# A change to a kernel

A Trainium2 kernel in raw Bass. Each change is traced through the code before it is run; then its result is given, and at the end why.

## The inputs

From the reference program:

~~~python
kernel_name = 'mk_sandwich_d2_jaxref_r8_529ce3'
~~~

The reference program's inputs, by name, type and shape:

~~~text
L0_attn_x: float32 [2, 1024, 128]
L0_attn_w_rms_mix: float32 [128]
L0_attn_w_rms_ffn: float32 [128]
L0_attn_Wg: float32 [128, 128]
L0_attn_bg: float32 [128]
L0_attn_Wv: float32 [128, 128]
L0_attn_bv: float32 [128]
L0_attn_Wd: float32 [128, 128]
L0_attn_bd: float32 [128]
L0_attn_W_gate: float32 [128, 384]
L0_attn_W_up: float32 [128, 384]
L0_attn_W_out: float32 [384, 128]
L0_ffn_Wqkv: float32 [6, 128, 3072]
L0_ffn_q_scale: float32 [6, 64]
L0_ffn_k_scale: float32 [6, 64]
L0_ffn_Wo: float32 [6, 1024, 128]
L0_ffn_ln_g: float32 [6, 128]
L0_ffn_ln_b: float32 [6, 128]
L0_ffn_W1: float32 [6, 128, 682]
L0_ffn_b1: float32 [6, 682]
L0_ffn_W2: float32 [6, 341, 128]
L0_ffn_b2: float32 [6, 128]
L1_attn_W_qkv: float32 [384, 128]
L1_attn_W_out: float32 [128, 128]
L1_ffn_gate_w: float32 [128, 8]
L1_ffn_Wg: float32 [8, 128, 256]
L1_ffn_Wu: float32 [8, 128, 256]
L1_ffn_Wd: float32 [8, 256, 128]
~~~

## The kernel

This version passes the check below. Parts that the changes do not touch are left out, as marked.

~~~python
import concourse.bass as bass
import numpy as np
from concourse import mybir
from contextlib import ExitStack
F32 = mybir.dt.float32
BF16 = mybir.dt.bfloat16
ALU = mybir.AluOpType
ACT = mybir.ActivationFunctionType
AX = mybir.AxisListType
P = 128
B, S, D = 2, 1024, 128
NT = S // P
HALF = 512
NH = S // HALF
DEPTH, HEADS, DH, WIN = 6, 16, 64, 32
PAIRS = HEADS // 2
CH = 4
CB = NT // CH
# ... lines 19 to 22 left out
NE, EI, TOPK = 8, 256, 128
# ... lines 24 to 26 left out
LAYERS = 6
class Flow:
    def __init__(self, ctx, nc, name):
        self.sem = ctx.enter_context(nc.semaphore(name))
        self.used = 0
    def take(self, n=1):
        self.used += n
        return self.used
    def peek(self, n):
        return self.used + n
# ... lines 37 to 40 left out
def mixed_layers_kernel(nc, a, out, stages):
    ctx = ExitStack()
    with ctx:
        def sb(name, shape, dt=F32):
            return ctx.enter_context(nc.sbuf_tensor(name, shape, dt))
        def flow(name):
            return Flow(ctx, nc, name)
        X = sb("X", [P, B * NT, D])
        XT = sb("XT", [P, B, S])
        XN = sb("XN", [P, S])
        YT = sb("YT", [P, S])
        NTOK = sb("NTOK", [P, NT, D])
        XS = sb("XS", [P, S])
        XS1 = sb("XS1", [P, S])
        ident = sb("ident", [P, P])
        identb = sb("identb", [P, P], BF16)
        bandmask = sb("bandmask", [P, 2, 2, 2 * WIN], BF16)
# ... lines 58 to 64 left out
        WQ = sb("WQ", [P, PAIRS * 384])
        WO = sb("WO", [P, PAIRS, D])
# ... lines 67 to 72 left out
        COSL = sb("COSL", [P, NT, 256])
        SINL = sb("SINL", [P, NT, 256])
# ... lines 75 to 77 left out
        XB = sb("XB", [P, CH, 512])
        VS = sb("VS", [P, CH, CB, P])
        SQ = sb("SQ", [P, 2, 8, DH])
        N2 = sb("N2", [P, 2, 8])
        RN = sb("RN", [P, 2, 8])
        R1 = sb("R1", [P, CB, 256])
        R1B = sb("R1B", [P, CB, 256])
        R2 = sb("R2", [P, CB, 256])
        RR = sb("RR", [P, CB, 256])
        QK = sb("QK", [P, 2, CB, 2, P])
        NMX = sb("NMX", [P, 4])
        PB = sb("PB", [P, 2, 4, 2 * WIN])
        PSUMS = sb("PSUMS", [P, 2, 4])
        RO = sb("RO", [P, 2, 4])
# ... lines 92 to 94 left out
        PS = ctx.enter_context(nc.psum_tensor("PS", [P, 8, HALF], F32))
# ... lines 96 to 104 left out
        WOA = BIG[:, 1152:1152 + FA].rearrange("p (j n) -> p j n", j=3)
        PA = BIG[:, 1536:1541]
        bandmask_f32 = BIG[:, 7168:7168 + 3 * KW].rearrange("p (m k) -> p m k", m=3)
        with nc.Block() as block:
# ... lines 109 to 121 left out
            def _(act):
                act.wait_ge(mask_loaded, 16)
                for g in range(4):
                    rows, keys = slice(WIN * g, WIN * g + WIN), slice(WIN * g, WIN * g + 2 * WIN)
# ... lines 126 to 141 left out
        to_tokens = flow("tile_transposed_to_tokens")
# ... lines 143 to 149 left out
        def norm(tokens=None, features=None, rms=False, eps=1e-5, dst=None, scale=None, bias=None,
                 residual=None):
            src = tokens if tokens is not None else (lambda t: bank_tiles(0, t))
            with nc.Block() as block:
# ... lines 154 to 169 left out
                def _(dve):
                    def statistics(tiles):
# ... lines 172 to 179 left out
                        cols = slice(tiles[0], tiles[0] + 4)
                        if rms:
# ... lines 182 to 184 left out
                            nc.vector.scalar_tensor_tensor(ve[:, cols], ms[:, cols], eps, mv[:, cols, 1],
                                                           ALU.add, ALU.add).then_inc(var_in.sem, 1)
# ... lines 187 to 189 left out
                    def normalise(tiles):
                        dve.wait_ge(rstd_in.sem, rstd_in.take())
                        done = ntok_in if dst is not None else res_in
                        for t in tiles:
                            if rms:
                                nc.vector.tensor_scalar(NTOK[:, t, :], src(t), rstd[:, t:t + 1], None,
                                                        ALU.mult).then_inc(done.sem, 1)
# ... lines 197 to 210 left out
                def _(pool):
                    for h in range(NH):
                        cols = slice(4 * h, 4 * h + 4)
# ... lines 214 to 231 left out
        if "A" in stages:
# ... lines 233 to 247 left out
            with nc.Fori(0, B) as b:
                norm(tokens=x_tiles(b), dst=XS[:, :])
                norm(features=XS, rms=True, eps=1e-6, dst=XN[:, :], scale=PA[:, 0:1])
                with nc.Block() as block:
# ... lines 252 to 259 left out
                    def _(act):
                        for h in range(NH):
                            cols = slice(h * HALF, (h + 1) * HALF)
# ... lines 263 to 269 left out
                    def _(dve):
                        for h in range(NH):
                            cols = slice(h * HALF, (h + 1) * HALF)
# ... lines 273 to 276 left out
                            nc.vector.tensor_scalar(SCA[:, cols], SCA[:, cols], 0.998, 0.001,
                                                    ALU.mult, ALU.add).then_inc(scan_in.sem, 1)
# ... lines 279 to 286 left out
                with nc.Block() as block:
                    @block.tensor
                    def _(pe):
                        for h in range(NH):
                            cols = slice(h * HALF, (h + 1) * HALF)
                            for j in range(3):
                                i = 3 * h + j
                                if i >= 2:
                                    pe.wait_ge(hidden_in.sem, hidden_in.peek(i - 1))
# ... lines 296 to 301 left out
                        for h in range(NH):
                            pe.wait_ge(hidden_in.sem, hidden_in.take(3))
                            for j in range(3):
                                mm = nc.tensor.matmul(PS[:, 4 + h, :], WOA[:, j, :],
                                                      HT[:, j, h * HALF:(h + 1) * HALF],
                                                      start=j == 0, stop=j == 2)
                            mm.then_inc(ffn_in.sem, 1)
# ... lines 309 to 317 left out
                    def _(dve):
                        for i in range(3 * NH):
                            h, j = i // 3, i % 3
                            dve.wait_ge(gates_act.sem, gates_act.take())
                            nc.vector.tensor_tensor(GSA[i % 2], PS[:, 2 * (i % 2), :], SGA[:, i % 2, :],
                                                    ALU.mult).then_inc(silu_in.sem, 1)
                            dve.wait_ge(ups_in.sem, ups_in.take())
                            dve.wait_ge(silu_in.sem, silu_in.take())
                            nc.vector.tensor_tensor(HT[:, j, h * HALF:(h + 1) * HALF], GSA[i % 2],
                                                    PS[:, 2 * (i % 2) + 1, :], ALU.mult)\
                                .then_inc(hidden_in.sem, 1)
                        for h in range(NH):
                            dve.wait_ge(ffn_in.sem, ffn_in.take())
                            nc.vector.tensor_tensor(YT[:, h * HALF:(h + 1) * HALF], PS[:, 4 + h, :],
                                                    X1[:, h * HALF:(h + 1) * HALF], ALU.add)
# ... lines 333 to 335 left out
        if "B" in stages:
            XSb = (XS, XS1)
            XBf = XB[:, :, :].rearrange("p c n -> p (c n)")
            VX = XB[:, :, 0:256].rearrange("p c (j n) -> p c j n", j=CB)
            COSk, SINk, R1k = (COSL, COSL1), (SINL, SINL1), (R1, R1B)
            SINs = [t[:, :, :].rearrange("p t (g v d) -> p t g v d", v=2, d=DH // 2) for t in SINk]
            R2s = R2[:, :, :].rearrange("p j (g v d) -> p j g v d", v=2, d=DH // 2)
            RRg = RR[:, :, :].rearrange("p j (g d) -> p (j g) d", d=DH)
            QKg = [QK[:, k, :, :, :].rearrange("p j k (h d) -> p (j k h) d", d=DH) for k in range(2)]
            SLOT = PAIRS * CH
            SLOTS = LAYERS * B
            TOTAL = SLOTS * SLOT
            PQ, TQ, SC, PX, PO = PS[:, 0:2, :], PS[:, 2, :], PS[:, 3:5, :], PS[:, 5, :], PS[:, 6:8, :]
            wq_dma = flow("wqkv_of_pair_dma")
            wq_in = flow("wqkv_of_pair_ready")
            layer_dma = flow("layer_weights_dma")
            layer_pe = flow("layer_weights_ready_for_pe")
            layer_act = flow("layer_weights_ready_for_act")
            layer_dve = flow("layer_weights_ready_for_dve")
            qks_dma = flow("qk_scales_dma")
            qks_in = flow("qk_scales_ready")
            qks_free = flow("qk_scales_used")
            table_in = flow("rotary_tables_scaled")
# ... lines 359 to 365 stand in the diff
            qkt_ps = flow("qk_transposed_in_psum")
# ... lines 367 to 374 stand in the diff
            vp_in = flow("values_and_transposed_probabilities_copied")
            v_in = flow("values_of_chunk_ready")
            vs_dma = flow("shifted_values_dma")
            vs_in = flow("shifted_values_ready")
            o_ps = flow("attention_out_in_psum")
            o_free = flow("attention_out_copied")
            x_in = flow("attention_residual_added")
            x_in_dve = flow("attention_residual_written")
            shift_in = flow("shifted_half_ready")
            xn_in = flow("normalised_half_ready")
            wo_in = flow("projected_half_in_psum")
# ... lines 386 to 391 left out
            xs_in = flow("shifted_layer_output_ready")
# ... lines 393 to 408 left out
            def make_tables(vec, l):
                for k, (dst, src) in enumerate(((COSk[l % 2], COS0), (SINk[l % 2], SIN0))):
                    vec.tensor_tensor(dst[:, :, :], src[:, :, :],
                                      QKS[:, k, :].unsqueeze(1).to_broadcast([P, NT, 256]), ALU.mult)\
                        .then_inc(table_in.sem, 1)
# ... lines 414 to 423 left out
            def there(m):
                return 0 <= m < TOTAL
            def where(m):
                return m // SLOT // B, m // SLOT % B, m % SLOT // CH, m % CH
# ... lines 428 to 435 left out
            WOUT, TOKS, FEAT, DOWN = (6, 7), (2, 5), (6, 7), (5, 3)
            def tokens_of(h):
                return [(t, PS[:, TOKS[h], (t % 4) * P:(t % 4 + 1) * P]) for t in range(4 * h, 4 * h + 4)]
            with nc.Block() as block:
                @block.sync
                def _(sp):
# ... lines 442 to 452 left out
                    sp.sem_inc(wq_in.sem, PAIRS)
                    sp.sem_inc(xs_in.sem, 4)
                    for g in range(-1, TOTAL + 3):
                        l, b, pair, c = where(g + 1)
                        loading = there(g) and where(g)[1] == B - 1 and g % CH == CH - 1 and where(g)[0] + 1 < LAYERS
                        if loading:
                            sp.wait_ge(wq_dma.sem, wq_dma.take(16))
                            sp.sem_inc(wq_in.sem, 1)
                        if there(g + 1):
                            sp.wait_ge(v_in.sem, v_in.take())
                            sp.dma_start(VS[WIN:P, c, :, :], VX[0:P - WIN, c, :, :]).then_inc(vs_dma.sem, 16)
# ... lines 464 to 466 left out
                            else:
                                o = (c - 1) * 512 + P
                                last = XBf[P - WIN:P, o:o + 768].rearrange("p (j n) -> p j n", j=2)
                                sp.dma_start(VS[0:WIN, c, :, :], last[:, :, 0:P]).then_inc(vs_dma.sem, 16)
                            sp.wait_ge(vs_dma.sem, vs_dma.take(32))
                            sp.sem_inc(vs_in.sem, 1)
                            if b == B - 1 and c == CH - 1 and l + 1 < LAYERS:
                                cols = slice(pair * 384, (pair + 1) * 384)
                                sp.dma_start(WQ[:, cols], a["wqkv"][l + 1, :, cols]).then_inc(wq_dma.sem, 16)
                        if g % (B * SLOT) == 6 and 1 <= g // (B * SLOT) < LAYERS - 1:
                            sp.wait_ge(qks_free.sem, qks_free.take())
                            load_scales(g // (B * SLOT) + 1)
                        if g % (B * SLOT) == 12:
                            sp.wait_ge(layer_dma.sem, layer_dma.take(4 * 16))
                            for f in (layer_pe, layer_act, layer_dve):
                                sp.sem_inc(f.sem, 1)
                            if g // (B * SLOT) < LAYERS - 1:
                                sp.wait_ge(qks_dma.sem, qks_dma.take(16))
                                sp.sem_inc(qks_in.sem, 1)
                        ffn = feed_forward_at(g)
                        if ffn and ffn[1] == B - 1 and ffn[0] + 1 < LAYERS:
                            sp.wait_ge(ffn_sp.sem, ffn_sp.take())
                            load_layer(ffn[0] + 1)
                    for f in (wq_dma, v_in, vs_dma, qks_free, layer_dma, qks_dma, ffn_sp):
                        f.settle(sp)
                @block.tensor
                def _(pe):
                    def feed_forward(l, b, g):
                        def project(h, heads):
                            for hp in heads:
                                mm = nc.tensor.matmul(PS[:, WOUT[h], :], WO[:, hp, :],
                                                      OTS[:, hp, h * HALF:(h + 1) * HALF],
                                                      start=hp == 0, stop=hp == PAIRS - 1)
                            if hp == PAIRS - 1:
                                mm.then_inc(wo_in.sem, 1)
                        def to_token_major(h):
# ... lines 503 to 505 left out
                            tr.then_inc(to_tokens.sem, 1)
                        def to_feature_major(h):
                            for t in range(4):
                                pe.wait_ge(ntok_in.sem, ntok_in.take())
                                tr = nc.tensor.transpose(PS[:, FEAT[h], t * P:(t + 1) * P],
                                                         NTOK[:, 4 * h + t, :], ident[:, :])
                            tr.then_inc(nfeat_in.sem, 1)
# ... lines 513 to 519 stand in the diff
                            if i >= 2:
                                used = i - 1 if i < 4 else i - 4
                                pe.wait_ge(gelu_free.sem, gelu_free.peek(used))
                            gate, up = GU[i % 2]
                            nc.tensor.matmul(gate[0:w, :], W1[:, FI + j * P:FI + j * P + w],
                                             XN[:, cols], start=True, stop=True).then_inc(gate_in.sem, 1)
                            nc.tensor.matmul(up[0:w, :], W1[:, j * P:j * P + w],
                                             XN[:, cols], start=True, stop=True).then_inc(up_in.sem, 1)
                        def down(h):
                            pe.wait_ge(gelu_free.sem, gelu_free.take(3))
                            for j, w in enumerate(FJ):
                                mm = nc.tensor.matmul(PS[:, DOWN[h], :], W2[0:w, j, :],
                                                      HB[0:w, j, h * HALF:(h + 1) * HALF],
                                                      start=j == 0, stop=j == 2)
                            mm.then_inc(wo_in.sem, 1)
# ... lines 535 to 550 left out
                        down(1)
                    def step(g):
                        values, probs, ffn = there(g + 1), there(g - 2), feed_forward_at(g)
                        if there(g):
                            pe.wait_ge(qk_in.sem, qk_in.take())
                            for k in range(2):
                                for j in range(CB):
# ... lines 558 to 565 stand in the diff
                            for h in range(2):
                                last = nc.tensor.transpose(
                                    PX[:, 256 + h * P:256 + (h + 1) * P],
                                    PB[:, g % 2, 2 * h:2 * h + 2, :].rearrange("p t k -> p (t k)"),
                                    ident[:, :])
                        if values:
                            l, b, pair, c = where(g + 1)
                            for j in range(CB):
                                t0 = (CB * c + j) * P
                                last = nc.tensor.matmul(PX[:, j * P:(j + 1) * P], XSb[b][:, t0:t0 + P],
                                                        WQ[:, pair * 384 + 256:(pair + 1) * 384],
                                                        start=True, stop=True)
                        if values or probs:
# ... lines 579 to 596 stand in the diff
                                        rows = slice(DH * h, DH * h + DH)
                                        t0 = window_start(c, w, t)
                                        mm = nc.tensor.matmul(
                                            SC[WIN * w:WIN * w + WIN, h, DH * t:DH * t + DH],
                                            QKT[rows, 0, WIN + t0:2 * WIN + t0],
# ... lines 602 to 651 stand in the diff
                def _(act):
                    def feed_forward(l, b):
                        def shift(h):
                            act.wait_ge(x_in.sem, x_in.take())
                            first = 1 if h == 0 else 0
                            nc.scalar.activation(
                                YT[D // 2:P, h * HALF + first:(h + 1) * HALF],
                                XT[D // 2:P, b, h * HALF - 1 + first:(h + 1) * HALF - 1],
                                ACT.Copy).then_inc(shift_in.sem, 1)
# ... lines 661 to 670 left out
                        def shift_out(h):
                            act.wait_ge(xo_in.sem, xo_in.take())
                            first = 1 if h == 0 else 0
                            nc.scalar.activation(
                                XSb[b][D // 2:P, h * HALF + first:(h + 1) * HALF],
                                XT[D // 2:P, b, h * HALF - 1 + first:(h + 1) * HALF - 1],
                                ACT.Copy).then_inc(xs_in.sem, 1)
# ... lines 678 to 683 left out
                            gelu(i)
                        affine(1)
                        for i in range(3, 6):
                            gelu(i)
                        if l + 1 < LAYERS:
                            for h in range(NH):
# ... lines 690 to 710 stand in the diff
                            nc.scalar.activation(
                                OTS[:, pair, c * CB * P:(c + 1) * CB * P]
# ... lines 713 to 718 stand in the diff
                                for t in range(2):
                                    u = 2 * h + t
                                    ex = nc.scalar.activation(PB[:, g % 2, u, :],
# ... lines 722 to 728 stand in the diff
                        step(g)
                    for f in (proj_in, qkt_ps, vp_ps, o_ps, nmx_in, layer_act, x_in, nfeat_in, gate_in, xo_in):
                        f.settle(act)
                @block.vector
                def _(dve):
                    def feed_forward(l, b):
                        def residual(h):
                            dve.wait_ge(wo_in.sem, wo_in.take())
                            cols = slice(h * HALF, (h + 1) * HALF)
                            nc.vector.tensor_tensor(XT[:, b, cols], XT[:, b, cols], PS[:, WOUT[h], :], ALU.add)\
                                .then_inc(x_in_dve.sem, 1)
                            dve.wait_ge(x_in_dve.sem, x_in_dve.take())
                            dve.sem_inc(x_in.sem, 1)
                            nc.vector.tensor_copy(YT[0:D // 2, cols], XT[0:D // 2, b, cols])\
                                .then_inc(shift_in.sem, 1)
                        def statistics(h):
                            dve.wait_ge(to_tokens.sem, to_tokens.take())
# ... lines 746 to 751 left out
                            nc.vector.tensor_scalar(ve[:, 4 * h:4 * h + 4], mv[:, 4 * h:4 * h + 4, 1],
                                                    1e-5, None, ALU.add).then_inc(var_in.sem, 1)
                        def normalise(h):
                            dve.wait_ge(rstd_in.sem, rstd_in.take())
                            for t, tile in tokens_of(h):
                                nc.vector.tensor_scalar(NTOK[:, t, :], tile, mv[:, t, 0:1],
                                                        rstd[:, t:t + 1], ALU.subtract, ALU.mult)\
                                    .then_inc(ntok_in.sem, 1)
                        def gated(i):
# ... lines 761 to 763 left out
                            nc.vector.scalar_tensor_tensor(
                                HB[0:w, j, h * HALF:(h + 1) * HALF], GU[i % 2][1][0:w, :],
                                PL[0:w, 2 + j:3 + j], GL[i % 2][0:w, :], ALU.add, ALU.mult)\
                                .then_inc(gelu_free.sem, 1)
                        def add_out(h):
                            dve.wait_ge(wo_in.sem, wo_in.take())
                            cols = slice(h * HALF, (h + 1) * HALF)
                            nc.vector.scalar_tensor_tensor(XT[:, b, cols], PS[:, DOWN[h], :], PL[:, 8:9],
                                                           XT[:, b, cols], ALU.add, ALU.add)\
                                .then_inc(xo_dve.sem, 1)
                            dve.wait_ge(xo_dve.sem, xo_dve.take())
                            if l + 1 < LAYERS:
                                dve.sem_inc(xo_in.sem, 1)
                            if h == NH - 1:
                                dve.sem_inc(ffn_pe.sem, 1)
                                if b == B - 1 and l + 1 < LAYERS:
                                    dve.sem_inc(ffn_sp.sem, 1)
                            if l + 1 < LAYERS:
                                nc.vector.tensor_copy(XSb[b][0:D // 2, cols], XT[0:D // 2, b, cols])\
                                    .then_inc(xs_in.sem, 1)
                        if b == 0:
                            dve.wait_ge(layer_dve.sem, layer_dve.take())
# ... lines 786 to 791 left out
                        gated(1)
                        normalise(1)
                        for i in range(2, 4):
                            gated(i)
                        add_out(0)
                        gated(4)
# ... lines 798 to 855 stand in the diff
                def _(pool):
                    def feed_forward(l, b):
                        for h in range(NH):
                            pool.wait_ge(var_in.sem, var_in.take())
                            nc.gpsimd.tensor_tensor(rstd[:, 4 * h:4 * h + 4], ve[:, 4 * h:4 * h + 4],
                                                    minus_half[:, 0:4], ALU.pow).then_inc(rstd_in.sem, 1)
                        if b == 0 and l + 1 < LAYERS:
                            pool.wait_ge(qks_in.sem, qks_in.take())
                            make_tables(nc.gpsimd, l + 1)
# ... lines 865 to 872 stand in the diff
                            nc.gpsimd.tensor_tensor(RN[:, g % 2, :], N2[:, g % 2, :], minus_half[:, :],
                                                    ALU.pow)
                        if feed_forward_at(g):
                            feed_forward(*feed_forward_at(g))
                    for g in range(-3, TOTAL + 3):
                        step(g)
                    for f in (rot_in, n2_in, var_in, qks_in):
                        f.settle(pool)
            with nc.Fori(0, B) as b:
                with nc.Block() as block:
                    @block.scalar
                    def _(act):
                        nc.scalar.activation(YT[:, :], XT[:, :, :].rearrange("p b s -> p (b s)")
                                             [:, bass.ds(b * S, S)], ACT.Copy)
                norm(features=YT, residual=x_batch(b))
        if "C" in stages:
            WC = BIG[:, 0:384]
# ... lines 890 to 905 left out
            CMASK = SQ[:, 0, :, :].rearrange("p g d -> p (g d)").rearrange("p (j n) -> p j n", n=P)
            VM = [r[:, :, :].rearrange("p a b -> p (a b)").rearrange("p (j n) -> p j n", n=P)
# ... lines 908 to 953 left out
            with nc.Fori(0, B) as b:
                norm(tokens=x_tiles(b), dst=XN[:, :])
                with nc.Block() as block:
                    @block.tensor
                    def _(pe):
                        for h in range(NH):
                            mm = nc.tensor.matmul(PS[:, h, :], WC[:, 256:384], XN[:, h * HALF:(h + 1) * HALF],
                                                  start=True, stop=True)
                        mm.then_inc(k_ps.sem, 1)
                        for t in range(NT):
                            if t >= 2:
                                pe.wait_ge(qv_free.sem, qv_free.peek(t - 1))
# ... lines 966 to 997 left out
                    def _(dve):
# ... lines 999 to 1003 left out
                        nc.vector.tensor_reduce(qh, SQ8, AX.X, ALU.max).then_inc(qs_in.sem, 1)
# ... lines 1005 to 1013 left out
                        nc.vector.tensor_tensor_scan(ZR, ONES, KE, 0.0, ALU.mult, ALU.add).then_inc(z_in.sem, 1)
# ... lines 1015 to 1028 left out
                        nc.vector.tensor_scalar(XS[:, :], ZR, 1e-9, None, ALU.add).then_inc(z_in.sem, 1)
# ... lines 1030 to 1039 left out
                with nc.Block() as block:
                    @block.tensor
                    def _(pe):
                        for t in range(NT + 1):
# ... lines 1044 to 1046 left out
                            for pair in range(2):
                                if 0 <= t - 1 < NT:
                                    pe.wait_ge(a_in.sem, a_in.take())
                                if t < NT:
                                    for g in (2 * pair, 2 * pair + 1):
                                        mm = nc.tensor.matmul(
# ... lines 1053 to 1056 left out
                            if 0 <= t - 1 < NT:
# ... lines 1058 to 1062 left out
                                for j in range(4):
                                    for g in range(4):
                                        rows = slice(32 * g, 32 * g + 32)
                                        mm = nc.tensor.matmul(PS[rows, 5, 0:P], VM[(t - 1) % 2][:, j, rows],
# ... lines 1067 to 1153 left out
        if "D" in stages:
            WGU = BIG[:, 0:NE * 2 * EI]
            WD = BIG[:, 4096:4096 + NE * 2 * D]
            GW = BIG[:, 6144:6144 + NE]
# ... lines 1158 to 1171 left out
            ONEHOT_T = COSL[:, 4:8, :].rearrange("p a b -> p (a b)")
# ... lines 1173 to 1176 left out
            SGD, GSD, HD, HTD = SQ[:, 0, 0:4, :].rearrange("p a b -> p (a b)"), R1[:, 0, :], \
# ... lines 1178 to 1219 left out
            with nc.Fori(0, B) as b:
                norm(tokens=x_tiles(b), dst=XN[:, :])
                with nc.Block() as block:
                    @block.tensor
                    def _(pe):
                        for t in range(NT):
                            mm = nc.tensor.matmul(PS[:, 0, NE * t:NE * t + NE], XN[:, t * P:(t + 1) * P], GW,
# ... lines 1227 to 1296 left out
            with nc.Fori(0, B) as b:
# ... lines 1298 to 1321 left out
                with nc.Block() as block:
                    @block.tensor
                    def _(pe):
                        def step(n, i):
                            now, coming = 0 <= n, 0 <= n + 1 < NE
                            if coming:
                                pe.wait_ge(hot_in.sem, hot_in.take())
                                for t in range(NT):
                                    mm = nc.tensor.matmul(
# ... lines 1331 to 1512 left out
~~~

## The check

Each version is built for the chip and then run in the instruction-level simulator with its race detector on. The run must end, and the outputs must be finite and agree with the reference within bounds. A version can fail by a data race, a semaphore race, a deadlock, NaN or inf, wrong values, a read of memory that it has not written, or a refusal by the build. The simulator fills memory that was never written with NaN and refuses most reads of bytes that still belong to an earlier tile.

## Change 1, to the kernel above

~~~diff
--- before.py
+++ after.py
@@ -359,7 +359,6 @@
             proj_in = flow("qkv_in_psum")
             rot_in = flow("rotation_products_ready")
             sq_in = flow("squares_ready")
-            pq_free = flow("qkv_banks_read")
             n2_in = flow("square_norms_ready")
             rr_in = flow("rotated_and_rnorm_ready")
             qk_in = flow("rotated_scaled_ready")
@@ -367,8 +366,7 @@
             qkt_in = flow("qk_feature_major_ready")
             sc_in = flow("head_scores_in_psum")
             nmx_in = flow("head_max_ready")
-            p_in = flow("probabilities_ready")
-            sc_free = flow("score_banks_read")
+            sc_free = flow("probabilities_ready_and_score_banks_read")
             ro_in = flow("softmax_sums_inverted")
             pn_in = flow("probabilities_normalised")
             vp_ps = flow("values_and_transposed_probabilities_in_psum")
@@ -513,7 +511,7 @@
                         def gate_and_up(i):
                             h, j = i // 3, i % 3
                             cols, w = slice(h * HALF, (h + 1) * HALF), FJ[j]
-                            if i == 0 and g + 3 < TOTAL:
+                            if i == 0 and there(g):
                                 pe.wait_ge(sc_free.sem, sc_free.peek(1))
                             if j == 0:
                                 pe.wait_ge(xn_in.sem, xn_in.take())
@@ -558,8 +556,52 @@
                                     tr = nc.tensor.transpose(TQ[:, (2 * k + j) * P:(2 * k + j + 1) * P],
                                                              QK[:, g % 2, j, k, :], ident[:, :])
                             tr.then_inc(qkt_ps.sem, 1)
+                        if there(g + 3):
+                            l, b, pair, c = where(g + 3)
+                            if g + 3 > 1:
+                                pe.wait_ge(rot_in.sem, g + 2)
+                            if g + 3 > 0 and (g + 3) % SLOT == 0:
+                                pe.wait_ge(xs_in.sem, xs_in.take(4))
+                            if b == 0 and c == 0:
+                                pe.wait_ge(wq_in.sem, wq_in.take())
+                            for j in range(CB):
+                                t0 = (CB * c + j) * P
+                                mm = nc.tensor.matmul(PQ[:, (g + 3) % 2, j * 256:(j + 1) * 256],
+                                                      XSb[b][:, t0:t0 + P],
+                                                      WQ[:, pair * 384:pair * 384 + 256],
+                                                      start=True, stop=True)
+                            mm.then_inc(proj_in.sem, 1)
+                        if there(g) or there(g - 3):
+                            pe.wait_ge(vp_in.sem, vp_in.take())
+                        if there(g):
+                            pe.sem_inc(v_in.sem, 1)
+                        if there(g - 3):
+                            c = (g - 3) % CH
+                            if g - 3 > 0:
+                                pe.wait_ge(o_free.sem, o_free.take())
+                            for w in range(4):
+                                for t in range(2):
+                                    for h in range(2):
+                                        keys = slice(2 * WIN * t, 2 * WIN * t + 2 * WIN)
+                                        vals = VX if w % 2 else VS
+                                        cols = 256 + P * h + WIN * w
+                                        mm = nc.tensor.matmul(
+                                            PO[DH * h:DH * h + DH, t, WIN * w:WIN * w + WIN],
+                                            vals[keys, c, w // 2, DH * h:DH * h + DH],
+                                            XB[keys, g % CH, cols:cols + WIN],
+                                            start=True, stop=True)
+                            mm.then_inc(o_ps.sem, 1)
                         if feed_forward_at(g - 1):
                             pe.wait_ge(ffn_pe.sem, ffn_pe.take())
+                        if there(g):
+                            c = g % CH
+                            if g > 0:
+                                pe.wait_ge(sc_free.sem, sc_free.take())
+                            for h in range(2):
+                                nc.tensor.matmul(
+                                    SC[:, h, 0:P], identb[:, :],
+                                    bandmask[:, 0 if c == 0 else 1, :, :].rearrange("p t k -> p (t k)"),
+                                    start=True, stop=False)
                         if probs:
                             pe.wait_ge(vs_in.sem, vs_in.take())
                             pe.wait_ge(pn_in.sem, pn_in.take())
@@ -579,18 +621,7 @@
                             last.then_inc(vp_ps.sem, 1)
                         if there(g):
                             c = g % CH
-                            masks_early = g > 0 and g + 2 < TOTAL
-                            if masks_early:
-                                pe.wait_ge(sc_free.sem, sc_free.take())
-                            else:
-                                pe.wait_ge(qkt_in.sem, qkt_in.take())
-                            for h in range(2):
-                                nc.tensor.matmul(
-                                    SC[:, h, 0:P], identb[:, :],
-                                    bandmask[:, 0 if c == 0 else 1, :, :].rearrange("p t k -> p (t k)"),
-                                    start=True, stop=False)
-                            if masks_early:
-                                pe.wait_ge(qkt_in.sem, qkt_in.take())
+                            pe.wait_ge(qkt_in.sem, qkt_in.take())
                             for t in range(2):
                                 for w in range(4):
                                     for h in range(2):
@@ -602,50 +633,19 @@
                                             QKT[rows, 1, t0:t0 + 2 * WIN],
                                             start=False, stop=t == 1)
                             mm.then_inc(sc_in.sem, 1)
-                        if there(g + 3):
-                            l, b, pair, c = where(g + 3)
-                            if g + 3 > 1:
-                                pe.wait_ge(pq_free.sem, pq_free.take())
-                            if g + 3 > 0 and (g + 3) % SLOT == 0:
-                                pe.wait_ge(xs_in.sem, xs_in.take(4))
-                            if b == 0 and c == 0:
-                                pe.wait_ge(wq_in.sem, wq_in.take())
-                            for j in range(CB):
-                                t0 = (CB * c + j) * P
-                                mm = nc.tensor.matmul(PQ[:, (g + 3) % 2, j * 256:(j + 1) * 256],
-                                                      XSb[b][:, t0:t0 + P],
-                                                      WQ[:, pair * 384:pair * 384 + 256],
-                                                      start=True, stop=True)
-                            mm.then_inc(proj_in.sem, 1)
-                        if values or probs:
-                            pe.wait_ge(vp_in.sem, vp_in.take())
-                        if values:
-                            pe.sem_inc(v_in.sem, 1)
-                        if probs and g - 2 > 0 or ffn:
-                            pe.wait_ge(o_free.sem, o_free.take())
                         if ffn:
+                            if values or probs:
+                                pe.wait_ge(vp_in.sem, vp_in.peek(1))
+                            pe.wait_ge(o_free.sem, o_free.peek(1))
                             feed_forward(*ffn, g)
-                        if probs:
-                            c = (g - 2) % CH
-                            for w in range(4):
-                                for t in range(2):
-                                    for h in range(2):
-                                        keys = slice(2 * WIN * t, 2 * WIN * t + 2 * WIN)
-                                        vals = VX if w % 2 else VS
-                                        cols = 256 + P * h + WIN * w
-                                        mm = nc.tensor.matmul(
-                                            PO[DH * h:DH * h + DH, t, WIN * w:WIN * w + WIN],
-                                            vals[keys, c, w // 2, DH * h:DH * h + DH],
-                                            XB[keys, (g + 1) % CH, cols:cols + WIN],
-                                            start=True, stop=True)
-                            mm.then_inc(o_ps.sem, 1)
                     def settle():
-                        for f in (qk_in, vs_in, pn_in, sc_free, qkt_in, pq_free, xs_in, wq_in, vp_in, o_free,
+                        for f in (qk_in, vs_in, pn_in, sc_free, qkt_in, xs_in, wq_in, vp_in, o_free,
                                   layer_pe, shift_in, ntok_in, xn_in, gelu_free, ffn_pe):
                             f.settle(pe)
                     for g in range(-3, TOTAL + 3):
                         step(g)
-                    pe.wait_ge(pq_free.sem, pq_free.take(2))
+                    pe.wait_ge(sc_free.sem, sc_free.take())
+                    pe.wait_ge(o_free.sem, o_free.take())
                     pe.wait_ge(ffn_pe.sem, ffn_pe.take())
                     settle()
                 @block.scalar
@@ -690,21 +690,12 @@
                                 shift_out(h)
                     def step(g):
                         values, probs = there(g + 1), there(g - 2)
-                        if there(g + 2):
-                            act.wait_ge(proj_in.sem, proj_in.take())
-                            nc.scalar.activation(SQ[:, g % 2, :, :].rearrange("p g d -> p (g d)"),
-                                                 PQ[:, g % 2, :], ACT.Square).then_inc(sq_in.sem, 1)
                         if there(g):
                             c = g % CH
                             act.wait_ge(qkt_ps.sem, qkt_ps.take())
                             nc.scalar.activation(
                                 QKT[:, :, WIN + c * CB * P:WIN + (c + 1) * CB * P],
                                 TQ.rearrange("p (k s) -> p k s", k=2), ACT.Copy).then_inc(qkt_in.sem, 1)
-                        if values or probs:
-                            cols = slice(0 if values else 256, 512 if probs else 256)
-                            act.wait_ge(vp_ps.sem, vp_ps.take())
-                            nc.scalar.activation(XB[:, (g + 1) % CH, cols], PX[:, cols], ACT.Copy)\
-                                .then_inc(vp_in.sem, 1)
                         if there(g - 3):
                             l, b, pair, c = where(g - 3)
                             act.wait_ge(o_ps.sem, o_ps.take())
@@ -713,6 +704,15 @@
                                 .rearrange("p (j t q) -> p t j q", j=CB, t=2),
                                 PO[:, :, 0:P].rearrange("p t (j q) -> p t j q", j=CB), ACT.Copy)\
                                 .then_inc(o_free.sem, 1)
+                        if there(g + 3):
+                            act.wait_ge(proj_in.sem, proj_in.take())
+                            nc.scalar.activation(SQ[:, (g + 3) % 2, :, :].rearrange("p g d -> p (g d)"),
+                                                 PQ[:, (g + 3) % 2, :], ACT.Square).then_inc(sq_in.sem, 1)
+                        if values or probs:
+                            cols = slice(0 if values else 256, 512 if probs else 256)
+                            act.wait_ge(vp_ps.sem, vp_ps.take())
+                            nc.scalar.activation(XB[:, (g + 1) % CH, cols], PX[:, cols], ACT.Copy)\
+                                .then_inc(vp_in.sem, 1)
                         if there(g):
                             act.wait_ge(nmx_in.sem, nmx_in.take())
                             for h in range(2):
@@ -722,7 +722,7 @@
                                                               SC[:, h, DH * t:DH * t + DH], ACT.Exp,
                                                               bias=NMX[:, u:u + 1],
                                                               accum_out=PSUMS[:, g % 2, u:u + 1])
-                            ex.then_inc(sc_free.sem if g + 3 < TOTAL else p_in.sem, 1)
+                            ex.then_inc(sc_free.sem, 1)
                         if feed_forward_at(g):
                             feed_forward(*feed_forward_at(g))
                     for g in range(-3, TOTAL + 3):
@@ -798,58 +798,55 @@
                         gated(5)
                         add_out(1)
                     def step(g):
-                        if there(g):
+                        if there(g + 2):
+                            l, b, pair, c = where(g + 2)
+                            t = slice(CB * c, CB * c + CB)
+                            qk = PQ[:, g % 2, :].rearrange("p (j n) -> p j n", j=CB)
+                            qk5 = qk.rearrange("p j (g v d) -> p j g v d", v=2, d=DH // 2)
+                            dve.wait_ge(sq_in.sem, sq_in.take())
+                            nc.vector.tensor_reduce(N2[:, g % 2, :], SQ[:, g % 2, :, :], AX.X, ALU.add)\
+                                .then_inc(n2_in.sem, 1)
+                            if (g + 2) % (B * SLOT) == 0:
+                                dve.wait_ge(table_in.sem, table_in.take(2))
+                                if 0 < l < LAYERS - 1:
+                                    dve.sem_inc(qks_free.sem, 1)
+                            nc.vector.tensor_tensor(R1k[g % 2][:, :, :], qk, COSk[l % 2][:, t, :], ALU.mult)
+                        if there(g - 2):
+                            k = g % 2
+                            dve.wait_ge(ro_in.sem, ro_in.take())
+                            nc.vector.tensor_tensor(
+                                PB[:, k, :, :], PB[:, k, :, :],
+                                RO[:, k, :].unsqueeze(2).to_broadcast([P, 4, 2 * WIN]), ALU.mult)\
+                                .then_inc(pn_in.sem, 1)
+                        if there(g + 1):
                             dve.wait_ge(rr_in.sem, rr_in.take())
-                            nc.vector.scalar_tensor_tensor(QKg[g % 2], RN[:, g % 2, :].unsqueeze(2)
-                                                           .to_broadcast([P, 8, DH]), 1e12, RRg,
-                                                           ALU.min, ALU.mult)\
-                                .then_inc(qk_in.sem, 1)
-                        if there(g + 1):
-                            l, b, pair, c = where(g + 1)
-                            t = slice(CB * c, CB * c + CB)
-                            qk5 = PQ[:, (g + 1) % 2, :].rearrange("p (j g v d) -> p j g v d", j=CB, v=2,
-                                                                  d=DH // 2)
+                        if there(g + 2):
                             nc.vector.tensor_tensor(
                                 R2s[:, :, :, :, :].rearrange("p j g v d -> p (j g) v d"),
                                 qk5[:, :, :, ::-1, :].rearrange("p j g v d -> p (j g) v d"),
                                 SINs[l % 2][:, t, :, :, :].rearrange("p j g v d -> p (j g) v d"), ALU.mult)\
                                 .then_inc(rot_in.sem, 1)
-                        if there(g + 2):
-                            dve.wait_ge(sq_in.sem, sq_in.take())
-                            nc.vector.tensor_reduce(N2[:, g % 2, :], SQ[:, g % 2, :, :], AX.X, ALU.add)\
-                                .then_inc(n2_in.sem, 1)
-                        k = (g - 1) % 2
+                        if there(g + 1):
+                            k = (g + 1) % 2
+                            nc.vector.scalar_tensor_tensor(QKg[k], RN[:, k, :].unsqueeze(2)
+                                                           .to_broadcast([P, 8, DH]), 1e12, RRg,
+                                                           ALU.min, ALU.mult)\
+                                .then_inc(qk_in.sem, 1)
                         if there(g - 1):
-                            if g + 2 >= TOTAL:
-                                dve.wait_ge(p_in.sem, p_in.take())
+                            k = (g - 1) % 2
+                            dve.wait_ge(sc_free.sem, g)
                             nc.vector.reciprocal(RO[:, k, :], PSUMS[:, k, :]).then_inc(ro_in.sem, 1)
-                        if there(g + 2):
-                            l, b, pair, c = where(g + 2)
-                            if (g + 2) % (B * SLOT) == 0:
-                                dve.wait_ge(table_in.sem, table_in.take(2))
-                                if 0 < l < LAYERS - 1:
-                                    dve.sem_inc(qks_free.sem, 1)
-                            t = slice(CB * c, CB * c + CB)
-                            nc.vector.tensor_tensor(R1k[g % 2][:, :, :],
-                                                    PQ[:, g % 2, :].rearrange("p (j n) -> p j n", j=CB),
-                                                    COSk[l % 2][:, t, :], ALU.mult)
                         if there(g):
                             dve.wait_ge(sc_in.sem, sc_in.take())
                             nc.vector.tensor_reduce(
                                 NMX[:, :].rearrange("p (h t) -> p h t", h=2),
                                 SC[:, :, 0:P].rearrange("p h (t k) -> p h t k", t=2),
                                 AX.X, ALU.max, negate=True).then_inc(nmx_in.sem, 1)
-                        if there(g - 1):
-                            dve.wait_ge(ro_in.sem, ro_in.take())
-                            nc.vector.tensor_tensor(
-                                PB[:, k, :, :], PB[:, k, :, :],
-                                RO[:, k, :].unsqueeze(2).to_broadcast([P, 4, 2 * WIN]), ALU.mult)\
-                                .then_inc(pn_in.sem, 1)
                         if feed_forward_at(g):
                             feed_forward(*feed_forward_at(g))
                     for g in range(-3, TOTAL + 3):
                         step(g)
-                    for f in (rr_in, table_in, sq_in, p_in, sc_in, ro_in, layer_dve, wo_in, x_in_dve, to_tokens,
+                    for f in (rr_in, table_in, sq_in, sc_in, ro_in, layer_dve, wo_in, x_in_dve, to_tokens,
                               stats_in, aggr_in, rstd_in, gelu_in, up_in, xo_dve):
                         f.settle(dve)
                 @block.gpsimd
@@ -865,8 +862,10 @@
                     def step(g):
                         if there(g + 1):
                             pool.wait_ge(rot_in.sem, rot_in.take())
-                            pool.sem_inc(pq_free.sem, 1)
-                            nc.gpsimd.tensor_tensor(RR[:, :, :], R1k[(g + 1) % 2][:, :, :], R2[:, :, :], ALU.add)\
+                            if g + 1 > 0:
+                                pool.wait_ge(qk_in.sem, g + 1)
+                            nc.gpsimd.tensor_tensor(RR[:, :, :], R1k[(g + 1) % 2][:, :, :], R2[:, :, :],
+                                                    ALU.add)\
                                 .then_inc(rr_in.sem, 1)
                         if there(g + 2):
                             pool.wait_ge(n2_in.sem, n2_in.take())
~~~

### Trace

1. Hunks in order.
   - Flows: `pq_free` and `p_in` go; `sc_free` now counts every chunk's Exp.
   - PE `gate_and_up`: the guard becomes `there(g)`.
   - PE step: the projection (PQ, banks 0-1) and attention-value product AV (PO, banks 6-7, now chunk g-3) move ahead of `ffn_pe`. Masks (SC, banks 3-4) move ahead of PX (bank 5). `vp_in` is taken one step later.
   - PE tail: `pq_free.take(2)` becomes one `sc_free` and one `o_free` take.
   - ACT: Square now handles chunk g+3, after the PO copy; the PX copy follows it.
   - DVE: reordered. R1 and R2 both handle chunk g+2, QK chunk g+1, and PB normalisation chunk g-2.
   - Pool: a new wait `qk_in >= g+1`; the `pq_free` increment goes.

2. TOTAL = 6·2·32 = 384. Does `rot_in >= g+2` protect PQ? PE step g writes chunk g+3 into bank (g+3)%2, last used by chunk g+1. DVE increments `rot_in` for chunk m as number m+1, so chunk g+1 is number g+2. First trips: chunks 0 and 1 need no wait; chunk 2 (g=-1) waits for 1, from DVE step -2. Last: g=380 waits for 382. R1 carries no increment, but it stands before R2 on the strict-FIFO DVE queue. ACT's Square of the same bank precedes both through `sq_in`. The bank is free when rewritten.

3. SQ, N2 and RN. Square of chunk g+3 overwrites chunk g+1's slot. Its `proj_in` follows rotation g+1, which follows that chunk's reduce. N2[g%2] is rewritten at DVE step g. Pool read chunk g there in its step g-2, before `rr_in` of chunk g, which DVE takes at step g-1. Pool cores may run apart, but completion of the later Pool add requires every core to have finished its earlier share. RN for chunk g+1 is written at Pool step g-1, and DVE reads it after `rr_in` of step g. Its overwrite with chunk g+2 follows `pool.wait_ge(qk_in.sem, g + 1)`, meaning chunk g's QK is finished.

4. R1, R2, RR. R2 has one buffer: DVE writes chunk g+2 after `dve.wait_ge(rr_in.sem, rr_in.take())` for chunk g+1, so Pool has finished with it. R1k[g%2] was read for chunk g, whose `rr_in` was taken one step earlier. RR is rewritten only after the same `qk_in` wait. QK[(g+1)%2] was last read by transposes of chunk g-1; DVE has already taken `sc_in` for that chunk, whose matmuls follow those transposes. These buffers close without a gap.

5. Is `vp_in` counted correctly after moving? ACT increments for g=-1..385, which is 387 times. PE takes for g=0..386, also 387. Take number g+1 at step g is ACT's copy of step g-1. The feed-forward needs the current copy and has `vp_in.peek(1)`. At g=386 neither values nor probs exists, so no extra increment is expected.

6. Could the later AV read an overwritten value slot? Chunk m=g-3 reads VX slot m%4 at PE step g, and ACT step g writes chunk g+1=m+4 into that same slot. ACT first waits on `o_ps` for this AV, then on `vp_ps`. The probabilities of m sit in slot (m+3)%4 = g%4, matching `XB[keys, g % CH, ...]`. For VS, SP may write chunk g+1's slot only after PE step g+1 increments `v_in`. That follows a `vp_in` reached after the AV. The DMA for m+1 may read the tail of slot m, yet PE step m+3 waits `vs_in` for m+1 before the overwriting copy can start. What SP does in the omitted c=0 lines is not shown.

7. PO and feed-forward banks. AV at step g takes `o_free` number g-3, ACT's copy of chunk g-4. In the feed-forward, `o_free.peek(1)` is g-2, the copy of chunk g-3. Old `o_free` count at an ffn step was also g-2, so OTS coverage is unchanged. After ffn at g, the next step writes PO before `ffn_pe`. Are 6 and 7 still being read? WOUT and FEAT use them, and each `gate_and_up` with j==0 waits `xn_in` for its half, after FEAT is consumed; `down(1)` waits `gelu_free.take(3)`, after the last `up` tile is read. The removed lines also ran AV directly after ffn. The DOWN results in banks 5 and 3 are what remains pending. The `ffn_pe` wait stands ahead of the masks (bank 3) and PX (bank 5).

8. GU is left out. Could the early projection hit its banks? During the earlier ffn, PQ held chunk g+3 and chunk g+2 still awaiting R2, so both banks 0 and 1 were live and cannot be GU scratch. TQ transposes before `ffn_pe` are unchanged.

9. `sc_free`: chunk m's Exp is number m+1. PE step g takes g; `peek(1)` in ffn gives g+1, chunk g's Exp. Total takes are 383 + 1 = 384. DVE waits for g before the reciprocal of chunk g-1 and before overwriting NMX. PB chunk g-2 is normalised after `ro_in` number g-1, issued at DVE step g-1. SC is masked with `start=True` and scored with `start=False`; PX matmuls between them use another bank, so no score group's written bits are cleared.

10. Can shared waits meet a settle? PE settles `sc_free` after its last AV, which needs `pn_in` of chunk 383, after DVE's wait for 384. PE settles `qk_in` after number 384, which needs the Pool add following Pool's wait for 383. Pool settles `rot_in` after consuming 384, which needs projection 383, past PE's last rotation wait of 382. Each added waiter is finished before the clear.

11. Is there a cycle? PE step g begins with `qk_in` of chunk g and rotation g+1, both from DVE step g-1 before its score waits. DVE step g begins with the Square from ACT step g-1, then publishes `pn_in`. Pool step g supplies `rr_in` from DVE step g-1's rotation and QK. PE's AV needs only ACT step g-1; ACT then consumes `o_ps`, `proj_in`, `vp_ps`, each already issued by PE without needing ACT's later actions. Scores need `qkt_in`, ACT's first action. SP's `v_in` for chunk g+1 comes at PE step g+1, and `vs_in` is needed only at g+3. No edge returns to an earlier wait. Tables for layer 1 are made near g=34 and needed at g=62; `xs_in` for slot 2 is needed at g=61, after slot 0's ffn at about g=34.

12. Operands keep their engines, shapes and dtypes. The riskiest access is AV's late read of VX in the slot ACT refills in the same step; `act.wait_ge(o_ps.sem, o_ps.take())` before the PX copy closes it. The unseen GU and settle lines leave some doubt, but the printed counts and bank uses all agree. The forecast is a pass.

Verdict before the run: it passes the check (chance of passing: 85 in 100).

### Result

The version passed the check. It also gave the right result on a Trainium2 chip.

## Why change 1 passed

A near version deadlocked:

~~~text
DeadlockException: Deadlock detected!
simulate(): machine quiescent with 30 timeline(s) still parked — deadlock:
  core 0 I-1384: parked on SemWait { wait: SyncWait { sync_type: semaphore, id: 129, ant_name: Some("qk_scales_used"), wait_mode: sem_ge_imm, wait_value: Some(1), wait_reg: None }, receive_overhead_ns: 0 }
  core 0 I-25422: parked on SemWait { wait: SyncWait { sync_type: semaphore, id: 144, ant_name: Some("values_and_transposed_probabilities_in_psum"), wait_mode: sem_ge_imm, wait_value: Some(76), wait_reg: None }, receive_overhead_ns: 8 }
[cut]
~~~

From that version to this one:

~~~diff
--- before.py
+++ after.py
@@ -635,5 +635,6 @@
                             mm.then_inc(sc_in.sem, 1)
                         if ffn:
-                            pe.wait_ge(vp_in.sem, vp_in.peek(1))
+                            if values or probs:
+                                pe.wait_ge(vp_in.sem, vp_in.peek(1))
                             pe.wait_ge(o_free.sem, o_free.peek(1))
                             feed_forward(*ffn, g)
@@ -808,4 +809,6 @@
                             if (g + 2) % (B * SLOT) == 0:
                                 dve.wait_ge(table_in.sem, table_in.take(2))
+                                if 0 < l < LAYERS - 1:
+                                    dve.sem_inc(qks_free.sem, 1)
                             nc.vector.tensor_tensor(R1k[g % 2][:, :, :], qk, COSk[l % 2][:, t, :], ALU.mult)
                         if there(g - 2):
~~~

The line easiest to lose was `dve.sem_inc(qks_free.sem, 1)`, because the diff moves the DVE block holding it. SP waits for it at g=70, 134, 198 and 262. DVE gives it at g=62, 126, 190 and 254, where `0 < l < LAYERS - 1` holds: four for four. It follows the `table_in` wait, so the tables have been made from QKS before SP reloads it.

The near version lacks the line, and SP parks on `qk_scales_used` at 1. At g=70 SP has already served chunk 71, so `vs_in` stops at 72. PE step 74 needs 73 for `probs`, and so never issues that step's `vp_ps`, number 74+2=76. ACT is parked on exactly 76. The deciding rule is counting from the code: a wait needs its increment.

The near version also lacks `if values or probs:` before `vp_in.peek(1)`. ACT increments `vp_in` 387 times. A feed-forward at g=386 would ask for 388. That is the likely place of the last one, but `feed_forward_at` is left out, and the run stopped earlier (not run).

In this version, `rot_in`, `qk_in` and `sc_free` order the reuse of PQ, RR and the score banks SC; `sc_free` also orders DVE's read of PSUMS after the Exp that writes it. The chip result was reported separately.

The trace in hindsight. Steps 2 to 11 decided it by counts. Step 5 closed the `vp_in` count: 387 against 387, with nothing new at g=386. No step counted `qks_free`, the pairing whose loss stopped the near version; step 11's search for cycles passed over it.

Step 3 is false in one place: RN for chunk g+1, "Its overwrite with chunk g+2". Chunk g+2 goes to `RN[:, g % 2, :]`, chunk g's slot; chunk g+1's is refilled by chunk g+3. The `qk_in` wait for g+1 does protect chunk g's slot, so the conclusion stands.

Steps 6, 8 and 10 touched left-out lines: SP's c=0 branch, GU and settle. The pass shows no fault there in the checked run.

To carry over. When a reordering moves a block that also carries a semaphore increment for another engine, pair every increment in that block with its wait by step number. Then check that a peeked wait in a tail step has a producer in that step.
